# Gating of the routed-expert chunks in the maxima phase moved from the Vector engine to GpSimd, with the gating semaphore shared by both engines

A Trainium2 kernel in raw Bass, reviewed for correctness before it was run.

## The reference

~~~python
import numpy as np
import jax
import jax.numpy as jnp
def _softmax(x, axis=-1):
    return jax.nn.softmax(x, axis=axis)
def _gelu(x):
    return jax.nn.gelu(x, approximate=True)
def _silu(x):
    return jax.nn.silu(x)
def _sigmoid(x):
    return jax.nn.sigmoid(x)
def _layernorm(x, axis=-1, eps=1e-05):
    m = jnp.mean(x, axis=axis, keepdims=True)
    v = jnp.var(x, axis=axis, keepdims=True)
    return (x - m) / jnp.sqrt(v + eps)
def _scatter_add(tgt, idx, src, axis=0):
    return tgt.at[idx].add(src)
def _segment_sum(src, seg, n):
    return jax.ops.segment_sum(src, seg, n)
kernel_name = 'mk_seq_postln_d1_jaxref_r8_8279a6'
def setup_inputs(seed: int=0):
    np.random.seed(seed)
    _w = jnp.asarray
    def _L0_attn_setup():
        import jax, jax.numpy as jnp
        import numpy as np
        HIDDEN = 256
        N_HEADS = 32
        HEAD_DIM = HIDDEN // N_HEADS
        SEQ = 256
        BATCH = 1
        CHUNK = 32
        TOPK = 4
        THETA = 10000.0
        EPS = 1e-06
        NEG = jnp.float32(-1e+30)
        def _rope(t):
            D = t.shape[-1]
            pos = jnp.arange(t.shape[1], dtype=jnp.float32)
            inv_freq = 1.0 / THETA ** (jnp.arange(0, D, 2, dtype=jnp.float32) / D)
            freqs = pos[:, None] * inv_freq[None, :]
            cos = jnp.cos(freqs)[None, :, None, :]
            sin = jnp.sin(freqs)[None, :, None, :]
            t1, t2 = (t[..., :D // 2], t[..., D // 2:])
            return jnp.concatenate([t1 * cos - t2 * sin, t1 * sin + t2 * cos], axis=-1)
        key = jax.random.key(seed)
        ks = jax.random.split(key, 8)
        s = 0.02
        return {'hidden_states': jax.random.normal(ks[0], (BATCH, SEQ, HIDDEN), jnp.float32), 'Wq': jax.random.normal(ks[1], (HIDDEN, HIDDEN), jnp.float32) * s, 'Wk': jax.random.normal(ks[2], (HIDDEN, HIDDEN), jnp.float32) * s, 'Wv': jax.random.normal(ks[3], (HIDDEN, HIDDEN), jnp.float32) * s, 'Wo': jax.random.normal(ks[4], (HIDDEN, HIDDEN), jnp.float32) * s, 'Wg1': jax.random.normal(ks[5], (HEAD_DIM, HIDDEN), jnp.float32) * s, 'Wg2': jax.random.normal(ks[6], (HIDDEN, HEAD_DIM), jnp.float32) * s, 'o_norm_weight': jnp.ones((HEAD_DIM,), jnp.float32)}
    _L0_attn_in = _L0_attn_setup()
    def _L0_ffn_setup():
        import jax, jax.numpy as jnp
        import numpy as np
        D_MODEL, D_FF, NS, NR, KR = (256, 176, 2, 16, 4)
        B, S = (4, 256)
        def _moe_forward(u, shared_w1, shared_b1, shared_w2, shared_b2, routed_w1, routed_b1, routed_w2, routed_b2, centroids, bias):
            b, s, d = u.shape
            flat = u.reshape(-1, d)
            T = flat.shape[0]
            h = jax.nn.relu(jnp.einsum('td,ndf->ntf', flat, shared_w1) + shared_b1[:, None, :])
            shared_out = jnp.einsum('ntf,nfd->td', h, shared_w2) + shared_b2.sum(0)
            out = flat + shared_out
            scores = jax.nn.sigmoid(flat @ centroids.T) + bias
            vals, idx = jax.lax.top_k(scores, KR)
            gating = jnp.zeros_like(scores).at[jnp.arange(T)[:, None], idx].set(vals)
            gating = gating / jnp.clip(gating.sum(-1, keepdims=True), 1e-08)
            def step(acc, ew):
                w1, b1, w2, b2, g = ew
                hj = jax.nn.relu(flat @ w1 + b1)
                yj = hj @ w2 + b2
                return (acc + yj * g[:, None], None)
            rout0 = jnp.zeros_like(flat)
            rout, _ = jax.lax.scan(step, rout0, (routed_w1, routed_b1, routed_w2, routed_b2, gating.T))
            return (out + rout).reshape(b, s, d)
        key = jax.random.key(seed)
        ks = jax.random.split(key, 10)
        s1 = 1.0 / np.sqrt(D_MODEL)
        s2 = 1.0 / np.sqrt(D_FF)
        return {'u': jax.random.normal(ks[0], (B, S, D_MODEL), dtype=jnp.float32), 'shared_w1': jax.random.normal(ks[1], (NS, D_MODEL, D_FF), dtype=jnp.float32) * s1, 'shared_b1': jnp.zeros((NS, D_FF), dtype=jnp.float32), 'shared_w2': jax.random.normal(ks[2], (NS, D_FF, D_MODEL), dtype=jnp.float32) * s2, 'shared_b2': jnp.zeros((NS, D_MODEL), dtype=jnp.float32), 'routed_w1': jax.random.normal(ks[3], (NR, D_MODEL, D_FF), dtype=jnp.float32) * s1, 'routed_b1': jnp.zeros((NR, D_FF), dtype=jnp.float32), 'routed_w2': jax.random.normal(ks[4], (NR, D_FF, D_MODEL), dtype=jnp.float32) * s2, 'routed_b2': jnp.zeros((NR, D_MODEL), dtype=jnp.float32), 'centroids': jax.random.normal(ks[5], (NR, D_MODEL), dtype=jnp.float32) * s1, 'bias': jnp.zeros((NR,), dtype=jnp.float32)}
    _L0_ffn_in = _L0_ffn_setup()
    _d = {'L0_attn_hidden_states': _L0_attn_in['hidden_states'], 'L0_attn_Wq': _L0_attn_in['Wq'], 'L0_attn_Wk': _L0_attn_in['Wk'], 'L0_attn_Wv': _L0_attn_in['Wv'], 'L0_attn_Wo': _L0_attn_in['Wo'], 'L0_attn_Wg1': _L0_attn_in['Wg1'], 'L0_attn_Wg2': _L0_attn_in['Wg2'], 'L0_attn_o_norm_weight': _L0_attn_in['o_norm_weight'], 'L0_ffn_shared_w1': _L0_ffn_in['shared_w1'], 'L0_ffn_shared_b1': _L0_ffn_in['shared_b1'], 'L0_ffn_shared_w2': _L0_ffn_in['shared_w2'], 'L0_ffn_shared_b2': _L0_ffn_in['shared_b2'], 'L0_ffn_routed_w1': _L0_ffn_in['routed_w1'], 'L0_ffn_routed_b1': _L0_ffn_in['routed_b1'], 'L0_ffn_routed_w2': _L0_ffn_in['routed_w2'], 'L0_ffn_routed_b2': _L0_ffn_in['routed_b2'], 'L0_ffn_centroids': _L0_ffn_in['centroids'], 'L0_ffn_bias': _L0_ffn_in['bias']}
    _x0 = _d['L0_attn_hidden_states']
    _d['L0_attn_hidden_states'] = jax.random.normal(jax.random.fold_in(jax.random.key(seed), 1), (8, 512, 256), dtype=_x0.dtype)
    del _x0
    return _d
def reference(L0_attn_hidden_states, L0_attn_Wq, L0_attn_Wk, L0_attn_Wv, L0_attn_Wo, L0_attn_Wg1, L0_attn_Wg2, L0_attn_o_norm_weight, L0_ffn_shared_w1, L0_ffn_shared_b1, L0_ffn_shared_w2, L0_ffn_shared_b2, L0_ffn_routed_w1, L0_ffn_routed_b1, L0_ffn_routed_w2, L0_ffn_routed_b2, L0_ffn_centroids, L0_ffn_bias):
    def _L0_attn_ref(hidden_states, Wq, Wk, Wv, Wo, Wg1, Wg2, o_norm_weight):
        import jax, jax.numpy as jnp
        import numpy as np
        HIDDEN = 256
        N_HEADS = 32
        HEAD_DIM = HIDDEN // N_HEADS
        SEQ = 256
        BATCH = 1
        CHUNK = 32
        TOPK = 4
        THETA = 10000.0
        EPS = 1e-06
        NEG = jnp.float32(-1e+30)
        def _rope(t):
            D = t.shape[-1]
            pos = jnp.arange(t.shape[1], dtype=jnp.float32)
            inv_freq = 1.0 / THETA ** (jnp.arange(0, D, 2, dtype=jnp.float32) / D)
            freqs = pos[:, None] * inv_freq[None, :]
            cos = jnp.cos(freqs)[None, :, None, :]
            sin = jnp.sin(freqs)[None, :, None, :]
            t1, t2 = (t[..., :D // 2], t[..., D // 2:])
            return jnp.concatenate([t1 * cos - t2 * sin, t1 * sin + t2 * cos], axis=-1)
        B, S, _ = hidden_states.shape
        H, D, C = (N_HEADS, HEAD_DIM, CHUNK)
        NC = S // C
        q = (hidden_states @ Wq.T).reshape(B, S, H, D)
        k = (hidden_states @ Wk.T).reshape(B, S, H, D)
        v = (hidden_states @ Wv.T).reshape(B, S, H, D)
        q, k = (_rope(q), _rope(k))
        kmean = k.reshape(B, NC, C, H, D).mean(axis=2)
        gate = jnp.einsum('bshd,bnhd->bhsn', q, kmean)
        pos = jnp.arange(S)
        q_chunk = pos // C
        chunk_ids = jnp.arange(NC)
        future = chunk_ids[None, :] > q_chunk[:, None]
        self_blk = chunk_ids[None, :] == q_chunk[:, None]
        gate = jnp.where(future[None, None], NEG, gate)
        gate = jnp.where(self_blk[None, None], -NEG, gate)
        _, topk_idx = jax.lax.top_k(gate, TOPK)
        sel = jax.nn.one_hot(topk_idx, NC, dtype=jnp.bool_).any(axis=-2)
        allowed = jnp.take(sel, q_chunk, axis=-1)
        causal = pos[None, :] <= pos[:, None]
        allowed = allowed & causal[None, None]
        scale = 1.0 / np.sqrt(D)
        scores = jnp.einsum('bshd,bthd->bhst', q, k) * scale
        scores = jnp.where(allowed, scores, NEG)
        p = jax.nn.softmax(scores, axis=-1)
        o = jnp.einsum('bhst,bthd->bshd', p, v)
        g = (hidden_states @ Wg1.T @ Wg2.T).reshape(B, S, H, D)
        rms = jax.lax.rsqrt(jnp.mean(o * o, axis=-1, keepdims=True) + EPS)
        o = o * rms * o_norm_weight * jax.nn.sigmoid(g)
        return o.reshape(B, S, H * D) @ Wo.T
    def _L0_ffn_ref(u, shared_w1, shared_b1, shared_w2, shared_b2, routed_w1, routed_b1, routed_w2, routed_b2, centroids, bias):
        import jax, jax.numpy as jnp
        import numpy as np
        D_MODEL, D_FF, NS, NR, KR = (256, 176, 2, 16, 4)
        B, S = (4, 256)
        def _moe_forward(u, shared_w1, shared_b1, shared_w2, shared_b2, routed_w1, routed_b1, routed_w2, routed_b2, centroids, bias):
            b, s, d = u.shape
            flat = u.reshape(-1, d)
            T = flat.shape[0]
            h = jax.nn.relu(jnp.einsum('td,ndf->ntf', flat, shared_w1) + shared_b1[:, None, :])
            shared_out = jnp.einsum('ntf,nfd->td', h, shared_w2) + shared_b2.sum(0)
            out = flat + shared_out
            scores = jax.nn.sigmoid(flat @ centroids.T) + bias
            vals, idx = jax.lax.top_k(scores, KR)
            gating = jnp.zeros_like(scores).at[jnp.arange(T)[:, None], idx].set(vals)
            gating = gating / jnp.clip(gating.sum(-1, keepdims=True), 1e-08)
            def step(acc, ew):
                w1, b1, w2, b2, g = ew
                hj = jax.nn.relu(flat @ w1 + b1)
                yj = hj @ w2 + b2
                return (acc + yj * g[:, None], None)
            rout0 = jnp.zeros_like(flat)
            rout, _ = jax.lax.scan(step, rout0, (routed_w1, routed_b1, routed_w2, routed_b2, gating.T))
            return (out + rout).reshape(b, s, d)
        return _moe_forward(u, shared_w1, shared_b1, shared_w2, shared_b2, routed_w1, routed_b1, routed_w2, routed_b2, centroids, bias)
    x = L0_attn_hidden_states
    x = _layernorm(x + _L0_attn_ref(x, L0_attn_Wq, L0_attn_Wk, L0_attn_Wv, L0_attn_Wo, L0_attn_Wg1, L0_attn_Wg2, L0_attn_o_norm_weight), axis=-1)
    x = _layernorm(x + _L0_ffn_ref(x, L0_ffn_shared_w1, L0_ffn_shared_b1, L0_ffn_shared_w2, L0_ffn_shared_b2, L0_ffn_routed_w1, L0_ffn_routed_b1, L0_ffn_routed_w2, L0_ffn_routed_b2, L0_ffn_centroids, L0_ffn_bias), axis=-1)
    return x
_drawn_inputs = setup_inputs
def setup_inputs(seed=0):
    import zlib
    import numpy as np
    out = dict(_drawn_inputs(seed))
    spreads = {'L0_attn_o_norm_weight': (1.0, 0.2),
     'L0_ffn_shared_b1': (0.0, 0.1),
     'L0_ffn_shared_b2': (0.0, 0.1),
     'L0_ffn_routed_b1': (0.0, 0.54),
     'L0_ffn_routed_b2': (0.0, 0.368),
     'L0_ffn_bias': (0.0, 0.1)}
    factors = {'L0_attn_Wg1': 8.0, 'L0_attn_Wg2': 8.0}
    for name, (base, spread) in spreads.items():
        noise = np.random.default_rng([zlib.crc32(name.encode()), seed]).standard_normal(out[name].shape)
        drawn = base * np.exp(spread * noise) if base else spread * noise
        out[name] = jnp.asarray(drawn.astype(out[name].dtype))
    for name, factor in factors.items():
        out[name] = (out[name] * factor).astype(out[name].dtype)
    return out
~~~

## The kernel before

This version passed the check below.

Parts that the change does not touch are left out, as marked.

~~~python
import struct
from contextlib import ExitStack
import concourse.bass as bass
from concourse import mybir
from concourse.alu_op_type import AluOpType as ALU
ACT = mybir.ActivationFunctionType
AX = mybir.AxisListType
F32 = mybir.dt.float32
F16 = mybir.dt.float16
BF16 = mybir.dt.bfloat16
I32 = mybir.dt.int32
P = 128
B, S, D = 8, 512, 256
H, HD = 32, 8
CHUNK, TOPK = 32, 4
NCH = S // CHUNK
NT = S // P
KT = D // P
CPT = P // CHUNK
KORDER = (0, 1, 3, 2)
HG = 4
NG = H // HG
SLOTS = 4
HW = 64
CR = SLOTS * HD
QW = D + D + D + HD
NE, NS, DF, KR = 16, 2, 176, 4
FS, FR = NS * DF, NE * DF
NSH = 3
CHUNKS = [(0, P), (P, P), (2 * P, FS - 2 * P)] + [(FS + P * i, P) for i in range(FR // P)]
NC = len(CHUNKS)
SCALE = HD ** -0.5
BIG = 1e30
PAD = -3e38
CHOSEN = 3e38
TOPW = NCH + 5
UNIT = 2.0 ** 15
OFF = 2.0 ** 15
ROOT = 0x5F3759DF
QUAD = ((-0.90352832, 1.70684787), (-4.24214712, 5.26569470))
LEAD = 0.274039956
DENOM = (HD * 1e-6) ** 0.5
MOFF = {3: 0, 2: 512, 0: 896, 1: 1024}
POFF = {0: 0, 1: 512, 3: 896, 2: 1024}
SW = 1280
NU = 5
TU = NG * NU
RING = 2
PAIRS = [n % 2 if n < 2 * NU else (2, 0, 1)[(n - 2 * NU) % 3] for n in range(TU)]
BACK = [next((k for k in range(1, n + 1) if PAIRS[n - k] == PAIRS[n]), 0) for n in range(TU)]
C_FIRST, C_TOPK, C_MAX, C_LATE = (0, 3), (3, 11), (11, 24), (24, 25)
MAX_STEPS = 1
MU = TU // MAX_STEPS
MC = (C_MAX[1] - C_MAX[0]) // MAX_STEPS
DEALT = [(0, 0), (0, 1), (0, 2), (-1, 3)]
# ... lines 56 to 58 left out
AT_SEL, AT_GATE, AT_NEG = (1, 2), (3, 4), 10
HALF = H // 2
def dealt(u):
    return DEALT[u * len(DEALT) // MU:(u + 1) * len(DEALT) // MU]
C_ID, C_COS, C_SIN, C_AVG, C_BM, C_GM, C_ONW, C_RB, C_B1 = 0, 128, 144, 160, 164, 180, 244, 245, 261
C_W = C_B1 + NC
H_ID, H_IND, H_RST = 0, 128, 192
H_W = H_RST + H * CPT * (2 + 3 + 4)
G_ID, G_CQ, G_W = 0, 128, 384
ROW_G1 = 64
GRING = 4
R_SEL, R_MAX = CR, CR + NCH
UNITS2 = struct.unpack("f", struct.pack("ee", UNIT, UNIT))[0]
FREE = [u for u in range(TU // 2, MU) if all(part != 2 for _, part in dealt(u - 1))][0:2 * NT:2]
def gate_pieces(c):
    f0 = (c - NSH) * P
    cut = min(P, DF - f0 % DF)
    return [(0, cut, f0 // DF)] + ([(cut, P, f0 // DF + 1)] if cut < P else [])
def gates_landed(m, c):
    g = m * (NC - NSH) + c - NSH
    return sum(len(gate_pieces(NSH + n % (NC - NSH))) for n in range(g % GRING, g + 1, GRING))
GP = 2 * NE + NS
GT = 64 + GP
def build(nc, xT_d, x_d, wa_d, wg2_d, wo_d, w1_d, w2_d, cent_d, b2_d, cf_d, ch_d, cg_d, out_d, gates_d, rows_d):
    with ExitStack() as ctx:
        def sb(name, shape, dt=F32):
            return ctx.enter_context(nc.sbuf_tensor(name, shape, dt))
        def sem(name):
            return ctx.enter_context(nc.semaphore(name))
        W1 = sb("W1", [P, 2, KT, FS + FR], F16)
        W2 = sb("W2", [P, 2, NC, D], F16)
        WA = sb("WA", [P, KT, QW])
        WO = sb("WO", [P, KT, D])
        CENT = sb("CENT", [P, 2, KT, NE], F16)
        WG2 = sb("WG2", [P, D])
        CF = sb("CF", [P, C_W])
        CH = sb("CH", [P, H_W], F16)
        CG = sb("CG", [P, G_W], BF16)
        xT = sb("xT", [P, KT, S])
        UK = sb("UK", [P, 6144])
        UQ = sb("UQ", [P, HG * SW])
        EK = UK[:, 0:4096].bitcast(F16).rearrange("p (t h w) -> p t h w", t=NT, h=H)
        rot = UK[:, 4096:6144].rearrange("p (t c) -> p t c", t=NT)
        EQ = UQ[:, 0:4096].bitcast(F16).rearrange("p (t h w) -> p t h w", t=NT, h=H)
        PT = (UK[:, 0:HG * SW].rearrange("p (h w) -> p h w", h=HG),
              UQ[:, :].rearrange("p (h w) -> p h w", h=HG))
        ropeb = sb("ropeb", [P, 2 * D])
        KB = ropeb[:, :].rearrange("p (k d) -> p k d", k=KT)
# ... lines 107 to 125 left out
        CM = sb("CM", [P, H, SW // CHUNK])
# ... lines 127 to 138 left out
        CENTF = er[:, 0:KT, :]
# ... lines 140 to 145 left out
        GR = sb("GR", [P, S])
# ... lines 147 to 154 left out
        PS = ctx.enter_context(nc.psum_tensor("PS", [P, 8, 512], F32))
        PSH = PS[:, :, :].bitcast(F16)
        BK_H, BK_Y, BK_G = (4, 5), 6, 2
        KM = D
        BK_PV, BK_OT, BK_AT = 4, 5, 3
# ... lines 160 to 219 left out
        pe_pv = sem("pe_pv")
        dve_o = sem("dve_o")
        pe_oT = sem("pe_oT")
        dve_otok = sem("dve_otok")
        dve_on = sem("dve_on")
        pe_aT = sem("pe_aT")
        act_aT = sem("act_aT")
        pe_att = sem("pe_att")
        dve_x1 = sem("dve_x1")
        dve_ln = sem("dve_ln")
        pe_x1T = sem("pe_x1T")
        act_x1T = sem("act_x1T")
        dve_x1T = sem("dve_x1T")
        pe_rt = sem("pe_rt")
        act_rt = sem("act_rt")
        dve_g = sem("dve_g")
        pe_gT = sem("pe_gT")
        pe_gF = sem("pe_gF")
        act_gT = sem("act_gT")
        act_gF = sem("act_gF")
        s_gd = sem("s_gd")
        s_gB = [sem(f"s_gB{n}") for n in range(GRING)]
        pe_h = sem("pe_h")
        s_hid = sem("s_hid")
        dve_h = sem("dve_h")
        s_high = sem("s_high")
        pool_hp = sem("pool_hp")
        pe_y = sem("pe_y")
        dve_z = sem("dve_z")
        dve_out = sem("dve_out")
        def settled_wait(eng, which, count):
            if not isinstance(count, int):
                count = eng.to_reg(count)
                eng.wait_ge(s_one, 1)
            eng.wait_ge(which, count)
        block = ctx.enter_context(nc.Block())
        N_CONST, N_SMALL = 4, 5
        @block.sync
        def _(sp):
            sp.sem_inc(s_out, 16)
            sp.dma_start(xT[:, :, :], xT_d[0:1].rearrange("o (k p) s -> p (o k) s", p=P)).then_inc(s_xT, 16)
            for dst, src in ((WA[:, :, :], wa_d.rearrange("(k p) n -> p k n", p=P)),
                             (CF[:, :], cf_d), (CH[:, :], ch_d), (CG[:, :], cg_d)):
                sp.dma_start(dst, src).then_inc(s_const, 16)
            w1_v = w1_d.rearrange("(k p) n -> k p n", p=P)
            w2_v = w2_d.rearrange("(c p) n -> p c n", p=P)
            k0f = kz[:, :, :].rearrange("p a s -> p (a s)").bitcast(F32)
            sp.dma_start(UK[:, 0:FS + FR], w1_v[0]).then_inc(s_w[0], 16)
            sp.dma_start(UQ[:, 0:FS + FR], w1_v[1]).then_inc(s_w[1], 16)
            for dst, src in ((WG2[0:HD, :], wg2_d), (WG2[ROW_G1:ROW_G1 + HD, :], wg2_d), (B2F, b2_d),
                             (WO[:, :, :], wo_d.rearrange("(k p) n -> p k n", p=P)),
                             (CENTF[:, :, :], cent_d.rearrange("(k p) n -> p k n", p=P))):
                sp.dma_start(dst, src).then_inc(s_small, 16)
            sp.dma_start(qf[:, 0:13 * D].rearrange("p (c n) -> p c n", n=D), w2_v[:, 0:13]).then_inc(s_w[2], 16)
            sp.dma_start(k0f[:, 0:12 * D].rearrange("p (c n) -> p c n", n=D), w2_v[:, 13:NC]).then_inc(s_w[3], 16)
            def load_xT(b):
                sp.dma_start(xT[:, :, :], xT_d[bass.ds(b, 1)].rearrange("o (k p) s -> p (o k) s", p=P)).then_inc(s_xT, 16)
            def load_x(b):
                settled_wait(sp, pool_v, (b + 1) * NG + 1)
                sp.dma_start(x[:, :, :], x_d[bass.ds(b, 1)].rearrange("o (t p) d -> p (o t) d", p=P)).then_inc(s_x, 16)
            def store(b):
                settled_wait(sp, dve_out, (b + 1) * NT)
                sp.dma_start(out_d[bass.ds(b, 1)].rearrange("o (t p) d -> p (o t) d", p=P), x1n[:, :, :]).then_inc(s_out, 16)
            def selection_out(b):
                for n in range(2):
                    sp.wait_ge(act_sel, 2 * b + n + 1)
                    sp.dma_start(rows_d[16 * n:16 * n + 16].rearrange("(q h) n s -> (h n) q s", q=2), stage_sel[n]).then_inc(s_sel, 16)
            def bias_rows(b, n):
                pairs = slice(H // 4 * n, H // 4 * (n + 1))
                if n == 0:
                    sp.wait_ge(s_sel, 32 * (b + 1))
                sp.wait_ge(pe_mx, b * TU + TU // 2 * (n + 1) + 1)
                for e in range(2):
                    r = 64 * e + R_SEL
                    sp.dma_start(qET[r:r + NCH, pairs, :], rows_d[HALF * n:HALF * (n + 1)].rearrange("(a e) n s -> e n a s", e=2)[e]
                                 ).then_inc(s_rows[n], 16)
                sp.wait_ge((act_neg, dve_neg)[n], b + 1)
                for e in range(2):
                    r = 64 * e + R_MAX
                    sp.dma_start(qET[r:r + 1, pairs, :], negT[e::2, n, :]).then_inc(s_rows[n], 16)
            def spread_gates(m):
                sp.wait_ge(act_gF, m + 1)
                sp.dma_start(gates_d[m % 2], gF[:, :]).then_inc(s_gd, 16)
                sp.wait_ge(s_gd, 16 * m + 16)
                for c in range(NSH, NC):
                    if m < B - 2 and c == NSH + GRING:
                        sp.wait_ge(pe_g1, m + 2)
                        load_xT(m + 2)
                    if m < B - 1 and c == C_MAX[0] + 7:
                        selection_out(m + 1)
                    if m < B - 1 and c == NC - 1:
                        bias_rows(m + 1, 0)
                    g = m * (NC - NSH) + c - NSH
                    if g >= GRING:
                        sp.wait_ge(dve_h, g - GRING + 2)
                    for p0, p1, e in gate_pieces(c):
                        sp.dma_start(gB[p0:p1, g % GRING, :], gates_d[m % 2, e:e + 1, :].to_broadcast([p1 - p0, S])
                                     ).then_inc(s_gB[g % GRING], 16)
            sp.wait_ge(pe_g1, 1)
            load_xT(1)
            selection_out(0)
            bias_rows(0, 0)
            bias_rows(0, 1)
            load_x(0)
            for b in range(1, B):
                spread_gates(b - 1)
                bias_rows(b, 1)
                store(b - 1)
                load_x(b)
            spread_gates(B - 1)
            store(B - 1)
            sp.wait_ge(s_out, 16 * B + 16)
        @block.tensor
        def _(pe):
            for credit in (pe_km, pe_gate, pe_mx, pe_oT):
                pe.sem_inc(credit, 1)
            pe.sem_inc(pe_y, 2)
            pe.sem_inc(pe_pv, 2)
# ... lines 338 to 346 left out
            def project_qk(b, j):
# ... lines 348 to 350 left out
                mm.then_inc(pe_proj, 1)
            def project(b, first, last):
                for j in range(first, last):
                    project_v(b, j)
                    project_qk(b, j)
            def rank_rows(b):
# ... lines 357 to 360 left out
                mm.then_inc(pe_g1, 1)
            def transpose_q(b, first, last):
                for m in range(KT):
                    for j in range(first, last):
# ... lines 365 to 435 left out
            def router(m):
                pe.wait_ge(dve_z, 2 * m + 1)
                pe.wait_ge(act_x1T, (m + 1) * KT)
                pe.wait_ge(dve_x1T, (m + 1) * KT)
# ... lines 440 to 461 left out
            def up(m, c, part):
                f0, w = hidden_cols(c)
                if part == 0:
                    pe.wait_ge(s_hid, m * NC + c + 1)
                for n in (2 * part, 2 * part + 1):
                    k, (a, e) = n // 3, ((0, 0), (0, 1), (1, 0))[n % 3]
                    mm = pe.matmul(PS[0:w, BK_H[c % 2], :], W1[:, a, k, bass.ds(f0, w)], x1T[:, e, k, :],
                                   start=(n == 0), stop=(n == 5))
                if part == 2:
                    mm.then_inc(pe_h, 1)
            def down(m, c, slot, j):
                w = hidden_cols(c)[1]
                if j == 0:
# ... lines 475 to 482 left out
            def turn(b, m, more):
# ... lines 484 to 532 left out
                def selection_rows(c, n):
                    pe.wait_ge(dve_sel, b + 1)
                    if m is not None:
                        pe.wait_ge(s_hid, m * NC + c + 2)
                    for q in range(2):
                        for j in range(NT):
# ... lines 539 to 542 left out
                def gate_half(c, i):
                    if m is not None:
                        pe.wait_ge(s_hid, m * NC + c + 2)
                    r = ROW_G1 * i
                    for j in range(2):
# ... lines 548 to 558 left out
                for u in range(MU):
# ... lines 560 to 564 left out
                    for cc, part in dealt(u):
                        c = C_MAX[0] + cc
                        if part == 0 and cc - 1 in AT_SEL:
                            pe.wait_ge(act_sel, 2 * b + AT_SEL.index(cc - 1) + 1)
                        if part == 0 and cc - 1 in AT_GATE:
                            pe.wait_ge(act_eg, 2 * b + AT_GATE.index(cc - 1) + 1)
                        if part == 0 and cc - 1 == AT_NEG:
                            pe.wait_ge(act_neg, b + 1)
# ... lines 573 to 580 left out
                        if part == 2 and cc == AT_NEG:
                            if m is not None:
                                pe.wait_ge(s_hid, m * NC + c + 2)
                            maxima_rows(BK_H[(c + 1) % 2], 0)
                def late_down(c, parts):
                    for j in parts if m is not None else ():
                        down(m, c, c % 2, j)
                def unit(g, d):
# ... lines 589 to 593 left out
                    if n == 2 * NU and m is not None:
                        pe.wait_ge(dve_z, 2 * m + 3)
                    if n == TU // 2:
                        pe.wait_ge(s_rows[1], 64 * (b + 1))
                    key_unit(g, PAIRS[n], d)
                def outputs(g, gs, n):
                    t = KORDER[n]
                    pe.wait_ge(pool_p, (b * NG + g) * NT + n + 1)
                    if n == 0:
                        pe.wait_ge(pool_v, b * NG + g + 1 + 1)
                        pe.wait_ge(dve_o, b * NG + g + 1)
                    o, w = POFF[t], S - P * t
                    for hh in range(HG):
# ... lines 607 to 610 left out
                def to_tokens(g):
                    n = b * NG + g
                    pe.wait_ge(dve_o, n + 1 + 1)
                    pe.wait_ge(dve_otok, n + 1)
                    for j in range(NT):
                        mm = pe.transpose(PS[:, BK_OT, j * P:(j + 1) * P], osb[:, j * P:(j + 1) * P], ident)
# ... lines 617 to 636 left out
                if m is not None:
                    pe.wait_ge(s_hid, (m + 1) * NC + 2)
                outputs(0, 0, 0)
                unit(1, 1)
# ... lines 641 to 666 left out
                def project_out(k):
                    pe.wait_ge(act_aT, b * KT + k + 1)
                    pe.wait_ge(dve_otok, (b + 1) * NG + 1)
                    for j in range(NT):
                        mm = pe.matmul(PS[:, 4 + j // 2, (j % 2) * D:(j % 2 + 1) * D], aT[:, k, j * P:(j + 1) * P],
# ... lines 672 to 708 left out
        def _(act):
            for credit in (act_kz, act_eq):
                act.sem_inc(credit, 1)
            act.sem_inc(s_hid, 2)
            act.wait_ge(s_const, 16 * N_CONST)
            nc.scalar.activation(hr[:, 1, 0:1], CF[:, 0:1], ACT.Exp).then_inc(act_p, RING)
            for n in range(2):
                act.wait_ge(s_w[n], 16)
                nc.scalar.activation(W1[:, 0, n, :], (UK, UQ)[n][:, 0:FS + FR], ACT.Copy).then_inc(act_w, 1)
            def high_w2(n):
                c0, c1 = ((0, 13), (13, NC))[n]
                act.wait_ge(s_w[n + 2], 16)
                src = qf if n == 0 else kz[:, :, :].rearrange("p a s -> p (a s)").bitcast(F32)
                nc.scalar.activation(W2[:, 0, c0:c1, :].rearrange("p c n -> p (c n)"), src[:, 0:(c1 - c0) * D],
                                     ACT.Copy).then_inc(act_w, 1)
            def relu(m, c, slot):
                w = CHUNKS[c][1] if isinstance(c, int) else P
                act.wait_ge(pe_h, m * NC + c + 1)
                act.wait_ge(pool_hp, m * NC + c + 1)
                bias = b1[0:w, c:c + 1] if isinstance(c, int) else b1[:, bass.ds(c, 1)]
                nc.scalar.activation(hr[0:w, slot, :], PS[0:w, BK_H[c % 2], :], ACT.Relu, bias=bias).then_inc(s_hid, 1)
            def high(m, c, slot):
                w = CHUNKS[c][1] if isinstance(c, int) else P
                if isinstance(c, int) and c < NSH:
                    act.wait_ge(s_hid, m * NC + c + 3)
                else:
                    act.wait_ge(dve_h, m * (NC - NSH) + c - NSH + 2)
                act.wait_ge(pe_y, m * NC + c + 1)
                nc.scalar.activation(hp[0:w, slot, 0, :], hr[0:w, slot, :], ACT.Copy).then_inc(s_high, 1)
            def chunks(m, first, last):
                for c in range(first, last):
                    relu(m, c, c % 2)
                    high(m, c, c % 2)
            def x1T_parts(m):
                for k in range(KT):
                    act.wait_ge(pe_x1T, m * KT + k + 1)
                    if k == 0:
                        act.wait_ge(pe_y, m * NC + 2)
                    nc.scalar.activation(x1T[:, 0, k, :], PS[:, 4 + k, :], ACT.Copy).then_inc(act_x1T, 1)
            def route(m):
                act.wait_ge(pe_rt, m + 1)
                nc.scalar.activation(er[:, :, :].rearrange("p t e -> p (t e)"), PS[:, BK_Y, 0:NT * NE], ACT.Exp,
                                     scale=-1.0).then_inc(act_rt, 1)
            def gate_rows(m):
# ... lines 753 to 757 left out
                nc.scalar.activation(gTp, PSH[0:GT, BK_Y + 1, 0:S], ACT.Copy).then_inc(act_gT, 1)
            def stack_high(b, first, last):
                for j in range(first, last):
                    act.wait_ge(dve_rope, b * NT + j + 1)
# ... lines 762 to 778 left out
            def copy_v(b, i):
                act.wait_ge(pe_v, 2 * b + i + 1)
                act.wait_ge(dve_x1, 2 * b + 1)
                nc.scalar.activation(v[:, 2 * i:2 * i + 2, :].rearrange("p t d -> p (t d)"), PS[:, BK_Y + i, :],
                                     ACT.Copy).then_inc(act_v, 1)
# ... lines 784 to 887 left out
            gate_rows(m)
            chunks(m, 2, NSH)
            for c in range(NSH, NC):
                relu(m, c, c % 2)
        @block.gpsimd
        def _(pool):
            for credit in (pool_v, pool_e):
                pool.sem_inc(credit, 1)
            pool.sem_inc(pool_hp, 2)
            zero = pool.to_reg(0.0)
            nc.gpsimd.memset(hp[:, :, :, :], 0.0).then_inc(s_one, 1)
            nc.gpsimd.memset(vst[:, :, :, :, HD:HD + 1], DENOM).then_inc(s_init, 1)
            pool.drain()
            pool.wait_ge(dve_w, 2)
            def low(m, c, slot):
                w = CHUNKS[c][1] if isinstance(c, int) else P
                pool.wait_ge(s_high, m * NC + c + 1)
                nc.gpsimd.tensor_tensor(hp[0:w, slot, 1, :], hr[0:w, slot, :], hp[0:w, slot, 0, :],
                                        ALU.subtract).then_inc(pool_hp, 1)
            def turn(b, m):
                def stack_low(j, n):
                    E, c0, hi, lo, step = ((EQ, 0, 0, 2, 1), (EK, D, 0, 1, 2))[n]
                    pool.wait_ge(act_e, (b * NT + j) * 2 + n + 1)
                    src = rot[:, j, c0:c0 + D].rearrange("p (h d) -> p h d", h=H).unsqueeze(2).to_broadcast([P, H, 2, HD])
                    e4 = E[:, j, :, 0:CR].rearrange("p h (s d) -> p h s d", s=SLOTS)
                    ins = nc.gpsimd.tensor_tensor(e4[:, :, lo:lo + step + 1:step, :], src,
                                                  e4[:, :, hi:hi + step + 1:step, :], ALU.subtract)
                    if n == 1:
                        ins.then_inc(pool_e, 1)
                settled_wait(pool, pe_pv, b * NG + 1)
                nc.gpsimd.memset(EK[:, :, :, R_MAX:HW].bitcast(F32), UNITS2)
                for j in range(NT):
                    nc.gpsimd.tensor_scalar(EK[:, j, :, CR:CR + NCH], ind[:, j:j + 1, :].to_broadcast([P, H, NCH]),
                                            1.0, 0.0, ALU.mult, ALU.add)
                settled_wait(pool, pe_pv, b * NG + 2)
                nc.gpsimd.memset(EQ[:, :, :, CR:HW].bitcast(F32), 0.0)
                stack_low(0, 0)
                stack_low(0, 1)
                stack_low(1, 0)
                if m is not None:
                    pool.wait_ge(dve_rope, (b + 1) * NT)
                stack_low(1, 1)
                stack_low(2, 0)
                stack_low(2, 1)
                if m is not None:
                    pool.wait_ge(dve_g, m + 1)
                    low(m, 0, 0)
                stack_low(3, 0)
                stack_low(3, 1)
                if m is not None:
                    for c in range(1, C_FIRST[1]):
                        low(m, c, c % 2)
                    for (first, last), steps in ((C_TOPK, NG // 2), (C_MAX, MAX_STEPS)):
                        n = (last - first) // steps
                        pool.drain()
                        for i in range(0, steps):
                            for u in range(n):
                                low(m, i * n + first + u, (first + u) % 2)
                def stage(g, gs):
                    settled_wait(pool, pe_pv, b * NG + g + 1)
                    vg = v[:, :, bass.ds(g * HG * HD, HG * HD)].rearrange("p t (h d) -> p t h d", h=HG)
                    nc.gpsimd.tensor_scalar(vst[:, gs % 2, :, :, 0:HD], vg, 1.0, 0.0, ALU.mult, ALU.add).then_inc(pool_v, 1)
                def causal(g, gs):
                    for n, t in enumerate(KORDER):
                        if g == 0 and n == 1 and m is not None:
                            for c in range(*C_LATE):
                                low(m, c, c % 2)
                        if n != 2:
                            settled_wait(pool, act_p, b * TU + g * NU + (2, HG, HG, NU)[n] + RING)
                        block = PT[gs % 2][:, :, POFF[t]:POFF[t] + P]
                        nc.gpsimd.affine_select(block, block, [[0, HG], [1, P]], ALU.is_ge, zero, base=0,
                                                channel_multiplier=-1).then_inc(pool_p, 1)
                settled_wait(pool, act_v, (b + 1) * 2)
                stage(0, 0)
                for i in range(0, NG // 2 - 1):
                    for u in range(2):
                        causal(i * 2 + u, u)
                        stage(i * 2 + u + 1, u + 1)
                causal(NG - 2, 0)
                stage(NG - 1, 1)
                causal(NG - 1, 1)
            turn(0, None)
            for b in range(1, B - 1):
                turn(b, b - 1)
            turn(B - 1, B - 2)
            for c in range(NC):
                low(B - 1, c, c % 2)
        @block.vector
        def _(dve):
            for credit in (dve_x1, dve_z, dve_o, dve_otok, dve_h):
                dve.sem_inc(credit, 1)
            dve.sem_inc(dve_cm, RING)
            dve.wait_ge(s_const, 16 * N_CONST)
            nc.vector.memset(PS[:, BK_PV, :], 0.0)
            nc.vector.memset(gsp[:, :, :, 2 * NE:GP], 1.0)
            nc.vector.memset(gsp[:, :, :, GP:64], 0.0)
            nc.vector.memset(cbias[:, 1:NT], 1.0)
            nc.vector.memset(sc[:, :, NE:TOPW], PAD)
            nc.vector.tensor_scalar(cbias[:, 0], gm_c[:, 0:1, :].to_broadcast([P, H, NCH]), -BIG / 2, None,
                                    ALU.is_lt).then_inc(s_init, 1)
            def low_w2(n):
                c0, c1 = ((0, 13), (13, NC))[n]
                dve.wait_ge(act_w, n + 3)
                src = qf if n == 0 else kz[:, :, :].rearrange("p a s -> p (a s)").bitcast(F32)
                nc.vector.tensor_tensor(W2[:, 1, c0:c1, :].rearrange("p c n -> p (c n)"), src[:, 0:(c1 - c0) * D],
                                        W2[:, 0, c0:c1, :].rearrange("p c n -> p (c n)"), ALU.subtract).then_inc(dve_w, 1)
            def link(ins):
                dve.drain()
                return ins
            def gated(m, c, slot, split=False):
                r = (m * (NC - NSH) + c - NSH) % GRING
                dve.wait_ge(s_gB[r], 16 * gates_landed(m, c))
                dve.wait_ge(s_hid, m * NC + c + 3)
                nc.vector.tensor_tensor(hr[:, slot, :], hr[:, slot, :], gB[:, r, :], ALU.mult).then_inc(dve_h, 1)
                if split:
                    dve.drain()
                    dve.wait_ge(pe_y, m * NC + c + 1)
                    nc.vector.tensor_copy(hp[:, slot, 0, :], hr[:, slot, :]).then_inc(s_high, 1)
            def inverse_root(n, between=None):
                a, y, t, w, z = (buf[:, 0:n] for buf in (ms, ry, rt, rw, rz))
                link(nc.vector.tensor_scalar(y.bitcast(I32), a.bitcast(I32), -0.5, float(ROOT), ALU.mult, ALU.add))
                link(nc.vector.tensor_tensor(t, y, y, ALU.mult))
                link(nc.vector.tensor_tensor(t, t, a, ALU.mult))
                nc.vector.scalar_tensor_tensor(out=w, in0=t, scalar=QUAD[0][0], in1=t, op0=ALU.add, op1=ALU.mult)
                link(nc.vector.scalar_tensor_tensor(out=z, in0=t, scalar=QUAD[1][0], in1=t, op0=ALU.add, op1=ALU.mult))
                if between is not None:
                    between()
                link(nc.vector.scalar_tensor_tensor(out=w, in0=w, scalar=QUAD[0][1], in1=y, op0=ALU.add, op1=ALU.mult))
                link(nc.vector.scalar_tensor_tensor(out=y, in0=z, scalar=QUAD[1][1], in1=w, op0=ALU.add, op1=ALU.mult))
            def layernorm(src, dst, done):
                for j in range(NT):
                    nc.vector.bn_stats(st6[:, j, :], src[:, j, :])
                dve.drain()
                for j in range(NT):
                    nc.vector.bn_aggr(mv[:, j, :], st6[:, j, :])
                dve.drain()
                link(nc.vector.tensor_scalar(ms[:, 0:NT], mv[:, :, 1], 1e-5, LEAD ** -2, ALU.add, ALU.mult))
                inverse_root(NT)
                for j in range(NT):
                    nc.vector.tensor_scalar(dst[:, j, :], src[:, j, :], mv[:, j, 0:1], ry[:, j:j + 1],
                                            ALU.subtract, ALU.mult).then_inc(done, 1)
            def x1T_parts(m):
                for k in range(KT):
# ... lines 1031 to 1053 left out
            def residual(m):
                dve.wait_ge(pe_y, (m + 1) * NC + 2)
                for i in range(2):
                    xs = x1n[:, 2 * i:2 * i + 2, :].rearrange("p t d -> p (t d)")
                    nc.vector.scalar_tensor_tensor(out=xs, in0=xs, scalar=2.0, in1=PS[:, BK_Y + i, :],
                                                   op0=ALU.mult, op1=ALU.add).then_inc(dve_z, 1)
            def finish(m):
                dve.drain()
                layernorm(x1n, x1n, dve_out)
                dve.drain()
            def rope(b, first, last):
                for j in range(first, last):
                    o = rot[:, j, :].rearrange("p (h u f) -> p h u f", h=2 * H, u=2)
# ... lines 1067 to 1079 left out
            def block_diagonal(b):
                dve.wait_ge(pe_km, b + 1 + 1)
                for k in range(KT):
                    nc.vector.tensor_tensor(
                        KB[:, k, :].rearrange("p (h n) -> p h n", n=NCH),
                        PS[:, BK_G, KM + k * NCH:KM + (k + 1) * NCH].unsqueeze(1).to_broadcast([P, 16, NCH]),
                        bmask.unsqueeze(2).to_broadcast([P, 16, NCH]), ALU.mult).then_inc(dve_kb, 1)
            def best(b, j, bank, part):
                w = CPT * (j + 1)
# ... lines 1089 to 1116 left out
            def turn(b, m, more):
# ... lines 1118 to 1125 left out
                else:
# ... lines 1127 to 1129 left out
                    nc.vector.tensor_tensor(B2[64:GT], B2F[64:GT], B2[64:GT], ALU.subtract).then_inc(dve_w, 1)
                    nc.vector.tensor_scalar(WO[:, :, :], WO[:, :, :], onw, None, ALU.mult).then_inc(dve_w, 1)
                waiting = iter(range(*C_TOPK) if m is not None else ())
                def gate_next():
                    for c in waiting:
# ... lines 1135 to 1141 left out
                for j, bank in ((2, 0), (3, 1)):
# ... lines 1143 to 1148 left out
                    gate_next()
                for _ in range(*C_TOPK):
                    gate_next()
                def maxima(j, n):
                    w = CPT * (j + 1)
                    heads = slice(HALF * n, HALF * (n + 1))
                    dve.drain()
                    link(nc.vector.scalar_tensor_tensor(out=rep[:, heads, 0:w], in0=cbias[:, j, heads, 0:w], scalar=-OFF * UNIT,
                                                        in1=CM[:, heads, MOFF[j] // CHUNK:MOFF[j] // CHUNK + w],
                                                        op0=ALU.mult, op1=ALU.add))
                    nc.vector.tensor_reduce(negm[:, j, heads], rep[:, heads, 0:w], AX.X, ALU.max, negate=True).then_inc(dve_bias, 1)
                settled_wait(dve, pe_gate, (b + 1) * 3 + 1)
                for i in range(0, MAX_STEPS):
                    for u in range(MU):
                        dve.wait_ge(pe_mx, b * TU + i * MU + u + 1 + 1)
                        h0, d = (i * (NG // MAX_STEPS) + u // NU) * HG, u % NU
                        src = PS[:, 2 * (u % RING):2 * (u % RING) + 2, :].rearrange("p e (c k) -> p e c k", k=CHUNK)
                        if d < HG:
                            dst = CM[:, bass.ds(h0 + 2 * (d % 2), 2), 16 * (d // 2):16 * (d // 2) + 16]
                        else:
                            dst = CM[:, bass.ds(h0, HG), 32:40].rearrange("p (a e) c -> p e a c", e=2)
                            src = src.rearrange("p e (a c) k -> p e a c k", a=2)
                        nc.vector.tensor_reduce(dst, src, AX.X, ALU.max).then_inc(dve_cm, 1)
                        for cc, part in dealt(u - 1) if m is not None and u else ():
                            if part == 2:
                                gated(m, C_MAX[0] + cc, (C_MAX[0] + cc) % 2)
                        if u in FREE:
                            maxima(FREE.index(u), 0)
                if m is not None:
                    dve.wait_ge(pe_h, m * NC + NC)
                    dve.wait_ge(pool_hp, m * NC + NC)
                    s_last = (NC - 1) % 2
                    nc.vector.tensor_scalar(hr[:, s_last, :], PS[:, BK_H[s_last], :], b1[:, NC - 1:NC], 0.0, ALU.add,
                                            ALU.max).then_inc(s_hid, 1)
                    dve.drain()
                    gated(m, NC - 1, s_last, split=True)
                for j in range(NT):
                    maxima(j, 1)
                dve.wait_ge(pe_neg, 2 * b + 2)
                nc.vector.tensor_scalar(negT[:, 1, :], PS[0:HALF, BK_H[1], :], 1.0 / UNIT, None, ALU.mult).then_inc(dve_neg, 1)
                def copy_outputs(g):
                    dve.wait_ge(pe_pv, b * NG + g + 1 + 2)
                    nc.vector.tensor_copy(osb[:, :], PS[:, BK_PV, :]).then_inc(dve_o, 1)
                def keep(g, u):
                    dve.wait_ge(pe_oT, b * NG + g + 1 + 1)
                    nc.vector.tensor_copy(otok[:, :, u * HG:(u + 1) * HG, :],
                                          PS[:, BK_OT, :].rearrange("p (t h d) -> p t h d", t=NT, h=HG)[:, :, :, 0:HD + 1]
                                          ).then_inc(dve_otok, 1)
                def two_groups(i, last):
                    w = 2 * HG * HD
                    eg_i = eg[:, :, bass.ds(i * w, w)]
# ... lines 1200 to 1212 left out
                    link(nc.vector.scalar_tensor_tensor(out=eg_4, in0=eg_4, scalar=1.0, in1=sq[:, :, :, 0:HD],
                                                        op0=ALU.add, op1=ALU.mult).then_inc(dve_on, 1))
                if m is not None:
                    residual(m)
# ... lines 1217 to 1228 left out
                for i in range(2):
                    dve.wait_ge(pe_att, 2 * b + i + 1)
                    nc.vector.tensor_tensor(x1n[:, 2 * i:2 * i + 2, :].rearrange("p t d -> p (t d)"), PS[:, 4 + i, :],
                                            x[:, 2 * i:2 * i + 2, :].rearrange("p t d -> p (t d)"), ALU.add).then_inc(dve_x1, 1)
                dve.drain()
                layernorm(x1n, x1n, dve_ln)
# ... lines 1235 to 1249 left out
def kernel(**inputs):
# ... lines 1251 to 1273 left out
    ch[:, H_RST:] = np.concatenate([np.tile(np.arange(w) != 0, H) for w in (2 * CPT, 3 * CPT, 4 * CPT)])
    cg = np.zeros((P, G_W), f32)
    cg[:, G_ID:G_ID + P] = np.eye(P)
    cg[:, G_CQ:G_CQ + 2 * P] = np.tile(np.where(p[None, :] > p[:, None], -BIG, 0.0), 2)
    cf[:, C_ONW] = np.tile(a["attn_o_norm_weight"], P // HD)
# ... lines 1279 to 1303 left out
    args = [nc.dram_tensor(key, val.shape, mybir.dt.from_np(val.dtype), kind="ExternalInput").ap()
            for key, val in arrays.items()]
    args.append(nc.dram_tensor("out", (B, S, D), F32, kind="ExternalOutput").ap())
    args.append(nc.dram_tensor("gates", (2, NE, S), F32, kind="Internal").ap())
    args.append(nc.dram_tensor("rows", (H, NCH, S), F16, kind="Internal").ap())
# ... lines 1309 to 1311 left out
~~~

## The change

The change takes the gate multiply for chunks 11 to 23 out of the Vector engine's maxima loop, so that engine spends the loop on reductions. GpSimd now multiplies each hidden chunk by its gate row just before it computes that chunk's low half. The semaphore `dve_h` becomes `s_gated`, because Vector still gates chunks 3 to 10 and 24 and GpSimd gates the rest. The two-level low loops on GpSimd are flattened and their drains dropped.

~~~diff
--- before.py
+++ after.py
@@ -240,9 +240,9 @@
         s_gd = sem("s_gd")
         s_gB = [sem(f"s_gB{n}") for n in range(GRING)]
         pe_h = sem("pe_h")
         s_hid = sem("s_hid")
-        dve_h = sem("dve_h")
+        s_gated = sem("s_gated")
         s_high = sem("s_high")
         pool_hp = sem("pool_hp")
         pe_y = sem("pe_y")
         dve_z = sem("dve_z")
@@ -310,9 +310,9 @@
                     if m < B - 1 and c == NC - 1:
                         bias_rows(m + 1, 0)
                     g = m * (NC - NSH) + c - NSH
                     if g >= GRING:
-                        sp.wait_ge(dve_h, g - GRING + 2)
+                        sp.wait_ge(s_gated, g - GRING + 2)
                     for p0, p1, e in gate_pieces(c):
                         sp.dma_start(gB[p0:p1, g % GRING, :], gates_d[m % 2, e:e + 1, :].to_broadcast([p1 - p0, S])
                                      ).then_inc(s_gB[g % GRING], 16)
             sp.wait_ge(pe_g1, 1)
@@ -731,9 +731,9 @@
                 w = CHUNKS[c][1] if isinstance(c, int) else P
                 if isinstance(c, int) and c < NSH:
                     act.wait_ge(s_hid, m * NC + c + 3)
                 else:
-                    act.wait_ge(dve_h, m * (NC - NSH) + c - NSH + 2)
+                    act.wait_ge(s_gated, m * (NC - NSH) + c - NSH + 2)
                 act.wait_ge(pe_y, m * NC + c + 1)
                 nc.scalar.activation(hp[0:w, slot, 0, :], hr[0:w, slot, :], ACT.Copy).then_inc(s_high, 1)
             def chunks(m, first, last):
                 for c in range(first, last):
@@ -903,8 +903,13 @@
                 w = CHUNKS[c][1] if isinstance(c, int) else P
                 pool.wait_ge(s_high, m * NC + c + 1)
                 nc.gpsimd.tensor_tensor(hp[0:w, slot, 1, :], hr[0:w, slot, :], hp[0:w, slot, 0, :],
                                         ALU.subtract).then_inc(pool_hp, 1)
+            def gated(m, c, slot):
+                r = (m * (NC - NSH) + c - NSH) % GRING
+                pool.wait_ge(s_gB[r], 16 * gates_landed(m, c))
+                pool.wait_ge(s_hid, m * NC + c + 3)
+                nc.gpsimd.tensor_tensor(hr[:, slot, :], hr[:, slot, :], gB[:, r, :], ALU.mult).then_inc(s_gated, 1)
             def turn(b, m):
                 def stack_low(j, n):
                     E, c0, hi, lo, step = ((EQ, 0, 0, 2, 1), (EK, D, 0, 1, 2))[n]
                     pool.wait_ge(act_e, (b * NT + j) * 2 + n + 1)
@@ -936,14 +941,13 @@
                 stack_low(3, 1)
                 if m is not None:
                     for c in range(1, C_FIRST[1]):
                         low(m, c, c % 2)
-                    for (first, last), steps in ((C_TOPK, NG // 2), (C_MAX, MAX_STEPS)):
-                        n = (last - first) // steps
-                        pool.drain()
-                        for i in range(0, steps):
-                            for u in range(n):
-                                low(m, i * n + first + u, (first + u) % 2)
+                    for c in range(*C_TOPK):
+                        low(m, c, c % 2)
+                    for c in range(*C_MAX):
+                        gated(m, c, c % 2)
+                        low(m, c, c % 2)
                 def stage(g, gs):
                     settled_wait(pool, pe_pv, b * NG + g + 1)
                     vg = v[:, :, bass.ds(g * HG * HD, HG * HD)].rearrange("p t (h d) -> p t h d", h=HG)
                     nc.gpsimd.tensor_scalar(vst[:, gs % 2, :, :, 0:HD], vg, 1.0, 0.0, ALU.mult, ALU.add).then_inc(pool_v, 1)
@@ -973,9 +977,9 @@
             for c in range(NC):
                 low(B - 1, c, c % 2)
         @block.vector
         def _(dve):
-            for credit in (dve_x1, dve_z, dve_o, dve_otok, dve_h):
+            for credit in (dve_x1, dve_z, dve_o, dve_otok, s_gated):
                 dve.sem_inc(credit, 1)
             dve.sem_inc(dve_cm, RING)
             dve.wait_ge(s_const, 16 * N_CONST)
             nc.vector.memset(PS[:, BK_PV, :], 0.0)
@@ -997,9 +1001,9 @@
             def gated(m, c, slot, split=False):
                 r = (m * (NC - NSH) + c - NSH) % GRING
                 dve.wait_ge(s_gB[r], 16 * gates_landed(m, c))
                 dve.wait_ge(s_hid, m * NC + c + 3)
-                nc.vector.tensor_tensor(hr[:, slot, :], hr[:, slot, :], gB[:, r, :], ALU.mult).then_inc(dve_h, 1)
+                nc.vector.tensor_tensor(hr[:, slot, :], hr[:, slot, :], gB[:, r, :], ALU.mult).then_inc(s_gated, 1)
                 if split:
                     dve.drain()
                     dve.wait_ge(pe_y, m * NC + c + 1)
                     nc.vector.tensor_copy(hp[:, slot, 0, :], hr[:, slot, :]).then_inc(s_high, 1)
@@ -1168,11 +1172,8 @@
                         else:
                             dst = CM[:, bass.ds(h0, HG), 32:40].rearrange("p (a e) c -> p e a c", e=2)
                             src = src.rearrange("p e (a c) k -> p e a c k", a=2)
                         nc.vector.tensor_reduce(dst, src, AX.X, ALU.max).then_inc(dve_cm, 1)
-                        for cc, part in dealt(u - 1) if m is not None and u else ():
-                            if part == 2:
-                                gated(m, C_MAX[0] + cc, (C_MAX[0] + cc) % 2)
                         if u in FREE:
                             maxima(FREE.index(u), 0)
                 if m is not None:
                     dve.wait_ge(pe_h, m * NC + NC)
~~~

## The check

The check is the build for the chip, then a run in the instruction-level simulator with its race detector on. The run must end, and the outputs must be finite and agree with the reference within bounds. The ways it can end:

A. it passes
B. a data race: two accesses to the same memory (SBUF, PSUM or DRAM) that nothing orders, a PSUM bank conflict among them
C. a semaphore race: a wait that different increments can meet, or an increment or clear that is not ordered with a wait and can change what the wait sees
D. deadlock or hang: instructions wait on each other for ever, whether the build finds the cycle, the simulator stops, or the run times out
E. NaN or inf turns up in an output or on the way
F. wrong values: finite, but they differ from the reference by more than the check allows
G. a read of memory that was never written or still holds another tile's data, or an access out of bounds
H. the build refuses the kernel: no space, an operand or instruction that the hardware rules do not allow, or a check of the builder such as low-precision accumulation
I. the chip stops the program with an error

## The review, before the run

**Coverage.** NC is 25. Vector gates `C_TOPK` 3..10 and the special chunk 24, and GpSimd gates `range(*C_MAX)` = 11..23. That is 8 + 13 + 1 = 22 increments per m, equal to NC - NSH. With one credit, `high` waits `m*22 + c - 3 + 2`, which is exactly gated(c). SP waits `g - GRING + 2`, which is gated(g-4), the previous user of that ring slot. After the last turn Vector gates, as before. Every visible use of `dve_h` is renamed.

**Handover 10 to 11.** GpSimd runs low(10) first. It waits for ACT's high(10), which waits for Vector's gated(10). Ordered.

**Handover 23 to 24 (least trusted).** Vector used to wait on `s_hid` for relu(23) inside the loop. Now it reaches `dve.wait_ge(pe_h, m * NC + NC)` and `pool_hp >= m*NC+25` without that wait. With two credits the second wait proves only low(22).
- If up(24) could finish before relu(23) and gated(23), Vector's relu(24) could stand in for relu(23) on `s_hid`.
- Its gated(24) could likewise meet ACT's wait for gated(23) on `s_gated`. Both would be semaphore races.
- up(24) itself only waits `s_hid >= m*NC+25`, which is relu(22). The deciding PE order lies in omitted lines.

The old version gives indirect evidence. There, high(23) on ACT and the split copy of 24 on Vector both raised `s_high`, and low(23) waited `m*NC+24`. Nothing in the printed lines shows that copy ordered after high(23): `pe_y >= m*NC+25` is down(22) and `pool_hp` is low(22). The old version passed the race detector. So either up(24) already follows high(23) on PE, which also orders gated(23) and relu(23), or the detector accepts this pattern. In time there is also room. Vector must finish the last reduction, relu(24) and a drain before gated(24). GpSimd can start gated(23) as soon as low(22) has ended, relu(23) is done and its gate rows have landed.

**Data in `hr`.** relu(c) waits for low(c-2). GpSimd's gated(c) waits `s_hid` for relu(c). ACT's high(c) waits `s_gated`, and low(c) waits `s_high`. The GpSimd write-then-read of `hr` is therefore separated by a semaphore chain. Vector's relu(24) overwrites slot 0 after low(22), which follows gated(22) and high(22).

**`gB` ring.** Each GpSimd read follows `s_gB[r] >= 16 * gates_landed(m, c)`. The refill waits for gated(c). Safe once the `s_gated` increments are ordered.

**Second maxima rows.** These reuse bank 5 after relu(23). Vector's gated(24) waits `s_hid >= m*NC+27`, which needs all 25 relus, and `maxima(j, 1)` follows it. The ordering survives.

**Removed drains.** `turn(0, None)` and the last low loop already ran without them. Successive `hp` low writes to one slot are ordered through `pe_y`, high and `s_high`. `EK`, `EQ` and `vst` are published by `pool_e` and `pool_v` as before.

**Deadlock.** gated(c) now stands behind low(c-1) on GpSimd. low(c-1) needs high(c-1), which needs gated(c-1) and down(c-3). None of these needs gated(c). SP's stops at chunk 18 (`selection_out`) and chunk 24 (`bias_rows`) depend on earlier chunks whose gates are already issued. The Vector loop has only lost waits.

**PSUM.** GpSimd touches only `hr`, `gB` and `hp` here. Vector on bank 4 and ACT on bank 5 may overlap, but they are different banks.

**Build and numerics.** It is the same fp32 product, on full 128-row chunks since c >= 3, with an operation form GpSimd already uses for subtract. Slots are `c % 2`, as in the old flattened indices.

Chances: A 0.60, B 0.07, C 0.23, D 0.05, E 0.01, F 0.02, G 0.01, H 0.01, I 0.00

Forecast: A

## The result

The version failed with a semaphore race.

~~~text
SemaphoreRace: DVE (I-17485) increments semaphore 176:s_hid from 26 to 27 and is not ordered after Pool (I-15410)'s wait for it >= 26, which can be met by Activation (I-12884) (incremented it to 26) and also by this update: on hardware the wait may pass after either.
~~~

## The repair

A later version passed the same check. Against the failing version:

~~~diff
--- before.py
+++ after.py
@@ -50,19 +50,19 @@
 BACK = [next((k for k in range(1, n + 1) if PAIRS[n - k] == PAIRS[n]), 0) for n in range(TU)]
 C_FIRST, C_TOPK, C_MAX, C_LATE = (0, 3), (3, 11), (11, 24), (24, 25)
 MAX_STEPS = 1
 MU = TU // MAX_STEPS
 MC = (C_MAX[1] - C_MAX[0]) // MAX_STEPS
 DEALT = [(0, 0), (0, 1), (0, 2), (-1, 3)]
 for _c in range(1, MC):
     DEALT += [(_c, 0), (_c - 2, 4), (_c, 1), (_c - 2, 5), (_c, 2), (_c - 2, 6), (_c - 1, 3)]
 DEALT += [(MC, 0), (MC, 1), (MC, 2)]
-AT_SEL, AT_GATE, AT_NEG = (1, 2), (3, 4), 10
+AT_SEL, AT_GATE, AT_NEG = (1, 2), (3, 4), 11
 HALF = H // 2
 def dealt(u):
     return DEALT[u * len(DEALT) // MU:(u + 1) * len(DEALT) // MU]
 C_ID, C_COS, C_SIN, C_AVG, C_BM, C_GM, C_ONW, C_RB, C_B1 = 0, 128, 144, 160, 164, 180, 244, 245, 261
 C_W = C_B1 + NC
 H_ID, H_IND, H_RST = 0, 128, 192
 H_W = H_RST + H * CPT * (2 + 3 + 4)
 G_ID, G_CQ, G_W = 0, 128, 384
 ROW_G1 = 64
@@ -1172,18 +1172,19 @@
                         else:
                             dst = CM[:, bass.ds(h0, HG), 32:40].rearrange("p (a e) c -> p e a c", e=2)
                             src = src.rearrange("p e (a c) k -> p e a c k", a=2)
                         nc.vector.tensor_reduce(dst, src, AX.X, ALU.max).then_inc(dve_cm, 1)
                         if u in FREE:
                             maxima(FREE.index(u), 0)
                 if m is not None:
                     dve.wait_ge(pe_h, m * NC + NC)
                     dve.wait_ge(pool_hp, m * NC + NC)
+                    dve.wait_ge(s_gated, (m + 1) * (NC - NSH))
                     s_last = (NC - 1) % 2
                     nc.vector.tensor_scalar(hr[:, s_last, :], PS[:, BK_H[s_last], :], b1[:, NC - 1:NC], 0.0, ALU.add,
                                             ALU.max).then_inc(s_hid, 1)
                     dve.drain()
                     gated(m, NC - 1, s_last, split=True)
                 for j in range(NT):
                     maxima(j, 1)
                 dve.wait_ge(pe_neg, 2 * b + 2)
                 nc.vector.tensor_scalar(negT[:, 1, :], PS[0:HALF, BK_H[1], :], 1.0 / UNIT, None, ALU.mult).then_inc(dve_neg, 1)
~~~

## Which parts matter

Each of these was run through the same check:

- only the part of the repair at lines 59 to 59 (from `AT_SEL, AT_GATE, AT_NEG = (1, 2), (3, 4), 10`) of the failing version: failed with a semaphore race, as before
- only the part of the repair at lines 1181 to 1181 (from `s_last = (NC - 1) % 2`) of the failing version: passed the check

## Why

**The lines.** GpSimd's new `gated` waits `pool.wait_ge(s_hid, m * NC + c + 3)` for chunks 11 to 23. Vector, after its maxima loop, waits only for `pe_h` and `pool_hp`. It then writes chunk 24's hidden values with `.then_inc(s_hid, 1)`. So `s_hid` has two incrementers, ACT's `relu` and this Vector instruction. The wait for chunk 23 had moved to a third engine.

**The arithmetic.** `s_hid` starts with two credits, and each chunk adds one. On m = 0, chunks 0 to 22 bring it to 25, ACT's relu(23) to 26 and Vector's relu(24) to 27. GpSimd's gated(23) waits for 0·25 + 23 + 3 = 26. These are the 26 and 27 of the message: the wait wants relu(23), but 25 plus Vector's increment is also 26.

**Why nothing orders the two.** In code order, Vector's last waits before its increment are `dve.wait_ge(pe_h, m * NC + NC)` and `dve.wait_ge(pool_hp, m * NC + NC)`.
- The first means up(24) has finished. up(24) waits for `s_hid` at 25, which is relu(22).
- The second, with two credits, means low(22) has finished. In GpSimd's code order low(22) comes before gated(23), so it says nothing about that wait.

**Why the older version was clean here.** Vector itself ran gated(23) inside the maxima loop. `DEALT`, printed with the repair, has 91 entries. (12, 2) is entry 85 and falls in `dealt(37)`, so Vector gated chunk 23 in trip u = 38. Its own wait for 26 therefore came before its own increment to 27. Moving the multiply to GpSimd removed that order without replacing it.

**The repair.** `dve.wait_ge(s_gated, (m + 1) * (NC - NSH))` sits before Vector's relu(24). `s_gated` has one credit, and chunks 3 to 23 are 21 increments. After gated(23) it therefore stands at 22m + 22, which is the awaited value. gated(23) is past its `s_hid` wait by then, and relu(23) has landed. The increment to 27 can no longer stand in for the one to 26.

This is a cure, because it restores the order that was lost. The same line also places Vector's gated(24) increment of `s_gated` after GpSimd's gated(23). That closes the matching hole for ACT's high(23), which waits for 22m + 22. Whether the tool would have reported that second hole was not run.

The runs of parts decide. The added wait alone passed. Changing `AT_NEG` from 10 to 11 alone failed as before, so it is not what cures the fault. It moves PE's `cc == AT_NEG` work one chunk later.

**Not settled.** The message does not say whether relu(23) in practice runs ahead of Vector's relu(24). Nor is it shown why the analogous pair on `s_high`, high(23) on ACT and the split copy on Vector, passed in the version before the change and in the repaired one.

## On a chip

It could do harm: if ACT's relu(23) came after Vector's relu(24) and GpSimd's gated(23) ran between the two, GpSimd would multiply old contents of `hr` slot 1, relu(23) would then overwrite them, and chunk 23 would go on without its gate. This rests on the code and on the tool's words that "on hardware the wait may pass after either"; how often the timing would allow it was not run.

## The review in hindsight

The review named the fault exactly and then forecast A. It wrote that "Vector's relu(24) could stand in for relu(23) on `s_hid`", that the `pool_hp` wait "proves only low(22)", and that up(24) waits only for relu(22). It gave C 0.23.

It talked itself out of this with "The old version gives indirect evidence." It took the passing `s_high` pair to mean that up(24) follows high(23) on PE, or that the detector accepts the pattern. Those were not the only possibilities. Vector's split copy comes later than relu(24), after `dve.wait_ge(pe_y, m * NC + c + 1)`, so any order that reaches Vector through that wait would cover the copy and not the increment of `s_hid`. A pass on one semaphore was carried to another without checking that the same waits stood before both increments.

The more direct comparison was in the diff, and the review itself had noted it: Vector now arrives "without that wait". The deleted `gated(m, C_MAX[0] + cc, ...)` call held the only visible wait that kept Vector's relu(24) behind relu(23), and nothing replaced it. The line "In time there is also room" also carried no weight, because a duration is not an order.

The counts, the renaming and the `gB` ring were checked correctly.

## What to carry to other kernels

When work moves from one engine to another, list the waits that the old engine performed on the way and ask which of its later increments relied on them. If a semaphore has incrementers on two engines, each wait meant for the earlier engine's increment that the later engine's increment could also meet needs the later engine's increment ordered after that one, for example by a wait that proves it. The Trainium skill's page "DMA: Bandwidth & Descriptors" shows the same arithmetic for two DMAs that share a semaphore: a later one's increments can fill the count meant for the earlier. A similar pattern that passed elsewhere does not close such a suspicion if waits stand before it that the suspect increment lacks.
